# A change to a kernel

A Trainium2 kernel in raw Bass. Each change is traced through the code before it is run; then its result is given, and at the end why.

## The reference

~~~python
import numpy as np
import jax
import jax.numpy as jnp
def _softmax(x, axis=-1):
    return jax.nn.softmax(x, axis=axis)
def _gelu(x):
    return jax.nn.gelu(x, approximate=True)
def _silu(x):
    return jax.nn.silu(x)
def _sigmoid(x):
    return jax.nn.sigmoid(x)
def _layernorm(x, axis=-1, eps=1e-05):
    m = jnp.mean(x, axis=axis, keepdims=True)
    v = jnp.var(x, axis=axis, keepdims=True)
    return (x - m) / jnp.sqrt(v + eps)
def _scatter_add(tgt, idx, src, axis=0):
    return tgt.at[idx].add(src)
def _segment_sum(src, seg, n):
    return jax.ops.segment_sum(src, seg, n)
kernel_name = 'mk_adj_preln_d2_adj_r2_8fb99b'
def setup_inputs(seed: int=0):
    np.random.seed(seed)
    _w = jnp.asarray
    def _rec_inputs():
        import jax
        import jax.numpy as jnp
        _gk = jax.random.key(seed)
        x = -0.0005963 + 1.001 * jax.random.normal(jax.random.fold_in(_gk, 1), (2048, 256), jnp.float32)
        _a = jax.random.bernoulli(jax.random.fold_in(_gk, 2), 0.0078125, (2048, 2048))
        _af = _a.astype(jnp.float32)
        adj = _af
        return (x, adj)
    x, adj = _rec_inputs()
    def _L0_gnn_setup():
        import jax, jax.numpy as jnp
        import numpy as np
        N = 3072
        D_IN = 256
        D_OUT = 256
        DENSITY = 0.005
        key = jax.random.key(seed)
        ks = jax.random.split(key, 12)
        x = jax.random.normal(ks[0], (N, D_IN), dtype=jnp.float32)
        adj_a = (jax.random.uniform(ks[1], (N, N)) < DENSITY).astype(jnp.float32)
        adj_b = (jax.random.uniform(ks[2], (N, N)) < DENSITY).astype(jnp.float32)
        W_sa = jax.random.normal(ks[3], (D_IN, D_OUT), dtype=jnp.float32) * (1.414 / np.sqrt(D_IN + D_OUT))
        a_sa = jax.random.normal(ks[4], (1, 2 * D_OUT), dtype=jnp.float32) * (1.414 / np.sqrt(1 + 2 * D_OUT))
        stdv = 1.0 / np.sqrt(D_OUT)
        W_gcnb = jax.random.uniform(ks[5], (D_IN, D_OUT), minval=-stdv, maxval=stdv, dtype=jnp.float32)
        b_gcnb = jax.random.uniform(ks[6], (D_OUT,), minval=-stdv, maxval=stdv, dtype=jnp.float32)
        s = 1.0 / np.sqrt(2 * D_IN)
        Wa = jax.random.uniform(ks[7], (1, 2 * D_IN), minval=-s, maxval=s, dtype=jnp.float32)
        ba = jax.random.uniform(ks[8], (1,), minval=-s, maxval=s, dtype=jnp.float32)
        Wb = jax.random.uniform(ks[9], (1, 2 * D_IN), minval=-s, maxval=s, dtype=jnp.float32)
        bb = jax.random.uniform(ks[10], (1,), minval=-s, maxval=s, dtype=jnp.float32)
        return {'x': x, 'adj_a': adj_a, 'adj_b': adj_b, 'W_sa': W_sa, 'a_sa': a_sa, 'W_gcnb': W_gcnb, 'b_gcnb': b_gcnb, 'Wa': Wa, 'ba': ba, 'Wb': Wb, 'bb': bb}
    _L0_gnn_all = _L0_gnn_setup()
    _L0_gnn_in = {k: v for k, v in _L0_gnn_all.items() if k in ('W_sa', 'a_sa', 'W_gcnb', 'b_gcnb', 'Wa', 'ba', 'Wb', 'bb')}
    del _L0_gnn_all
    def _L1_gnn_setup():
        import jax, jax.numpy as jnp
        import numpy as np
        N = 4096
        D_IN = 256
        D_OUT = 256
        NEG_BIG = -9000000000000000.0
        key = jax.random.key(seed)
        kx, ka, kw, kb, kn, ke = jax.random.split(key, 6)
        x = jax.random.normal(kx, (N, D_IN), dtype=jnp.float32)
        adj = (jax.random.uniform(ka, (N, N)) > 0.9).astype(jnp.float32)
        stdv = 1.0 / np.sqrt(D_OUT)
        weight = jax.random.uniform(kw, (D_IN, D_OUT), minval=-stdv, maxval=stdv, dtype=jnp.float32)
        bias = jax.random.uniform(kb, (D_OUT,), minval=-stdv, maxval=stdv, dtype=jnp.float32)
        node_w = jax.random.uniform(kn, (D_IN, 1), minval=-1.0, maxval=1.0, dtype=jnp.float32)
        stdv_e = 1.0 / np.sqrt(D_IN)
        edge_w = jax.random.uniform(ke, (D_IN, D_IN), minval=-stdv_e, maxval=stdv_e, dtype=jnp.float32)
        return {'x': x, 'adj': adj, 'weight': weight, 'bias': bias, 'node_w': node_w, 'edge_w': edge_w}
    _L1_gnn_all = _L1_gnn_setup()
    _L1_gnn_in = {k: v for k, v in _L1_gnn_all.items() if k in ('weight', 'bias', 'node_w', 'edge_w')}
    del _L1_gnn_all
    return {'x': x, 'adj': adj, 'L0_gnn_W_sa': _L0_gnn_in['W_sa'], 'L0_gnn_a_sa': _L0_gnn_in['a_sa'], 'L0_gnn_W_gcnb': _L0_gnn_in['W_gcnb'], 'L0_gnn_b_gcnb': _L0_gnn_in['b_gcnb'], 'L0_gnn_Wa': _L0_gnn_in['Wa'], 'L0_gnn_ba': _L0_gnn_in['ba'], 'L0_gnn_Wb': _L0_gnn_in['Wb'], 'L0_gnn_bb': _L0_gnn_in['bb'], 'L1_gnn_weight': _L1_gnn_in['weight'], 'L1_gnn_bias': _L1_gnn_in['bias'], 'L1_gnn_node_w': _L1_gnn_in['node_w'], 'L1_gnn_edge_w': _L1_gnn_in['edge_w']}
def reference(x, adj, L0_gnn_W_sa, L0_gnn_a_sa, L0_gnn_W_gcnb, L0_gnn_b_gcnb, L0_gnn_Wa, L0_gnn_ba, L0_gnn_Wb, L0_gnn_bb, L1_gnn_weight, L1_gnn_bias, L1_gnn_node_w, L1_gnn_edge_w):
    import jax
    import jax.numpy as jnp
    def _L0_gnn_ref(x, adj_a, adj_b, W_sa, a_sa, W_gcnb, b_gcnb, Wa, ba, Wb, bb):
        import jax, jax.numpy as jnp
        import numpy as np
        N = 3072
        D_IN = 256
        D_OUT = 256
        DENSITY = 0.005
        type_sum_a = adj_a @ x
        type_sum_b = adj_b @ x
        attn_a = jax.nn.sigmoid(jnp.concatenate([type_sum_a, x], axis=1) @ Wa.T + ba)
        attn_b = jax.nn.sigmoid(jnp.concatenate([type_sum_b, x], axis=1) @ Wb.T + bb)
        h = x @ W_sa
        Hd = h.shape[1]
        s_left = h @ a_sa[0, :Hd]
        s_right = h @ a_sa[0, Hd:]
        scores = s_left[:, None] + s_right[None, :]
        e = jnp.where(adj_a != 0, jnp.exp(-jax.nn.leaky_relu(scores, 0.01)), 0.0)
        attn = e / (jnp.sum(e, axis=1, keepdims=True) + 1e-05)
        x_a = attn @ h
        x_b = adj_b @ (x @ W_gcnb) + b_gcnb
        return jax.nn.sigmoid(attn_a * x_a + attn_b * x_b)
    def _L1_gnn_ref(x, adj, weight, bias, node_w, edge_w):
        import jax, jax.numpy as jnp
        import numpy as np
        N = 4096
        D_IN = 256
        D_OUT = 256
        NEG_BIG = -9000000000000000.0
        node_att = jax.nn.softmax(x @ node_w, axis=0)
        h = x @ edge_w
        e = h @ h.T
        e = jnp.where(adj > 0, e, NEG_BIG)
        edge_att = jax.nn.softmax(e, axis=1)
        combined_att = node_att * edge_att
        support = x @ weight
        output = adj * combined_att @ support
        return output + bias
    h = jnp.maximum(_layernorm(x, axis=-1), 0.0)
    x = x + _L0_gnn_ref(h, adj, adj, L0_gnn_W_sa, L0_gnn_a_sa, L0_gnn_W_gcnb, L0_gnn_b_gcnb, L0_gnn_Wa, L0_gnn_ba, L0_gnn_Wb, L0_gnn_bb)
    h = jnp.maximum(_layernorm(x, axis=-1), 0.0)
    x = x + _L1_gnn_ref(h, adj, L1_gnn_weight, L1_gnn_bias, L1_gnn_node_w, L1_gnn_edge_w)
    return x
_drawn_inputs = setup_inputs
def setup_inputs(seed=0):
    import zlib
    import numpy as np
    out = dict(_drawn_inputs(seed))
    spreads = {}
    factors = {'L0_gnn_W_sa': 3.599,
     'L0_gnn_a_sa': 61.982,
     'L0_gnn_b_gcnb': 26.481,
     'L0_gnn_Wa': 4.31,
     'L1_gnn_weight': 8.0,
     'L1_gnn_node_w': 8.0,
     'L1_gnn_edge_w': 8.0}
    for name, (base, spread) in spreads.items():
        noise = np.random.default_rng([zlib.crc32(name.encode()), seed]).standard_normal(out[name].shape)
        drawn = base * np.exp(spread * noise) if base else spread * noise
        out[name] = jnp.asarray(drawn.astype(out[name].dtype))
    for name, factor in factors.items():
        out[name] = (out[name] * factor).astype(out[name].dtype)
    return out
~~~

## The kernel

This version passes the check below. Parts that the changes do not touch are left out, as marked.

~~~python
import concourse.bass as bass
from concourse import mybir
from contextlib import ExitStack
def build_two_graph_blocks(nc: bass.Bass, x, adj, adj_t, W_sa, a_sa, W_gcnb, b_gcnb, Wa, ba, Wb, bb,
                           weight, bias, node_w, edge_w, out):
    f32, f32r = mybir.dt.float32, mybir.dt.float32r
    ALU = mybir.AluOpType
    ACT = mybir.ActivationFunctionType
    AX = mybir.AxisListType
    RED = bass.bass_isa.ReduceOp
    P = 128
    N, D = x.shape
    KD = D // P
    NT = N // P
    GT = 4
    GN = GT * P
    NG = N // GN
    PAIRS = NT // 2
    EW = 4
    ER = 4
    ZR = 3
    DX = D + 2
    DE = D + 4
    GCN_AFTER = [2, 4, 6, 7]
    SLOPE = 0.01
    NEG_BIG = 9.0e15
    F32_MAX = 3.0e38
    EPS_LN, EPS_ATT = 1e-5, 1e-5
    ctx = ExitStack()
    with ctx:
        def sb(name, shape, dt=f32, on=ctx):
            return on.enter_context(nc.sbuf_tensor(name, shape, dt))
        def sem(name):
            return ctx.enter_context(nc.semaphore(name))
        x_sb = sb("x_sb", [P, NT, D])
        z_sb = sb("z_sb", [P, ZR, GT, D])
        stage_hi = sb("stage_hi", [P, 2, KD, GN], f32r)
        stage_lo = sb("stage_lo", [P, 2, KD, GN], f32r)
        ident = sb("ident", [P, P])
        stats = sb("stats", [P, NT, 6])
# ... lines 41 to 47 left out
        wait_cell = sb("wait_cell", [P, 1])
        l0 = ExitStack()
        with l0:
            ab_hi = sb("ab_hi", [P, NT, 2, DE], f32r, l0)
            ab_lo = sb("ab_lo", [P, NT, 2, DE], f32r, l0)
            adj_ring = sb("adj_ring", [P, NT, GN], f32r, l0)
            e_hi = sb("e_hi", [P, ER, 2, GN], f32r, l0)
            e_lo = sb("e_lo", [P, ER, 2, GN], f32r, l0)
            sl_bc = sb("sl_bc", [P, N], f32, l0)
            s_right = sb("s_right", [P, NT], f32, l0)
            gate_x = sb("gate_x", [P, NT, 2], f32, l0)
            gate_z = sb("gate_z", [P, GT, 2], f32, l0)
            gate_t = sb("gate_t", [P, GT, 2], f32, l0)
            gate = sb("gate", [P, GT, 2], f32, l0)
            mv_block = sb("mv_block", [P, GT, 2], f32, l0)
            e_sum = sb("e_sum", [P, GT], f32, l0)
            e_rsum = sb("e_rsum", [P, GT], f32, l0)
            coef_a = sb("coef_a", [P, GT], f32, l0)
            yb, ya = z_sb[:, 0, :, :], z_sb[:, 2, :, :]
            y_end = z_sb[:, NG % ZR, :, :]
            w0 = ExitStack()
            with w0:
                w0_raw = sb("w0_raw", [P, KD, 2, DE], f32, w0)
                a_bc = sb("a_bc", [P, 2 * D], f32, w0)
                w0_hi = sb("w0_hi", [P, KD, 2, DE], f32r, w0)
                w0_lo = sb("w0_lo", [P, KD, 2, DE], f32r, w0)
                u_left = sb("u_left", [P, KD], f32, w0)
                ul_hi = sb("ul_hi", [P, KD, P], f32r, w0)
                ul_lo = sb("ul_lo", [P, KD, P], f32r, w0)
                u_junk = z_sb[:, 2, :, :]
            ew = sb("ew", [P, EW, 2, GN], f32, l0)
        hh_hi = sb("hh_hi", [P, KD, N], f32r)
        hh_lo = sb("hh_lo", [P, KD, N], f32r)
# ... lines 81 to 106 left out
        ps = ctx.enter_context(nc.psum_tensor("ps", [P, 8, GN], f32))
# ... lines 108 to 115 left out
        rstd_ready = sem("rstd_ready")
        u_ready, wsplit_hi, wsplit = sem("u_ready"), sem("wsplit_hi"), sem("wsplit")
        z_ready = sem("z_ready")
        tr_done = sem("tr_done")
        sthi_ready, stlo_ready = sem("sthi_ready"), sem("stlo_ready")
        g_done, g_hi, g_lo = sem("g_done"), sem("g_hi"), sem("g_lo")
        sl_done, sl_ready = sem("sl_done"), sem("sl_ready")
        sr_ready, gx_ready, ab_ready = sem("sr_ready"), sem("gx_ready"), sem("ab_ready")
        adj_loaded = [sem(f"adj_loaded{g}") for g in range(4)]
        adj_pe = sem("adj_pe")
        ew_s, ew_z, ew_x, ew_m = sem("ew_s"), sem("ew_z"), sem("ew_x"), sem("ew_m")
        ehi_ready = sem("ehi_ready")
        elo_ready = sem("elo_ready")
        e_used = sem("e_used")
        xb_free, xa_free = sem("xb_free"), sem("xa_free")
        gz_ready, gt_ready, gate_ready = sem("gz_ready"), sem("gt_ready"), sem("gate_ready")
        yb_ready, esum_ready, ersum_ready, coef_ready = (sem("yb_ready"), sem("esum_ready"),
                                                         sem("ersum_ready"), sem("coef_ready"))
        y_ready, yt_ready, x1_ready = sem("y_ready"), sem("yt_ready"), sem("x1_ready")
        x1_kept, mvb_ready = sem("x1_kept"), sem("mvb_ready")
# ... lines 136 to 157 left out
        def z_rows(n):
            if n < NG + 2:
                return z_sb[:, n % ZR, :, :]
            return em[:, n % 2, 0:GT * D].rearrange("p (t d) -> p t d", t=GT)
        def kview(w):
            return w.rearrange("(k p) c -> p k c", p=P)
        def three_products(pe_out, lhs_hi, lhs_lo, rhs_hi, rhs_lo):
            terms = [(lhs_hi, rhs_hi), (lhs_hi, rhs_lo), (lhs_lo, rhs_hi)]
            for n, (a, b) in enumerate(terms):
                for k in range(KD):
                    last = nc.tensor.matmul(pe_out, a(k), b(k), start=(n == 0 and k == 0),
                                            stop=(n == 2 and k == KD - 1))
            return last
        block = ctx.enter_context(nc.Block())
        @block.sync
        def _(sp):
            for g in range(NG):
                sp.dma_start(x_sb[:, g * GT:(g + 1) * GT, :], xg[g]).then_inc(x_loaded[g], 16)
                if g == 0:
                    sp.dma_start(w0_raw[:, :, 0, 0:D], kview(W_sa)).then_inc(w0_loaded, 16)
                    sp.dma_start(a_bc[:, :], a_sa[0].partition_broadcast(P)).then_inc(w0_loaded, 16)
                    sp.dma_start(w0_raw[:, :, 1, 0:D], kview(W_gcnb)).then_inc(w0_loaded, 16)
            sp.dma_start(bgc_bc[:, :], b_gcnb.partition_broadcast(P)).then_inc(vec_loaded, 16)
            sp.dma_start(bias_bc[:, :], bias.partition_broadcast(P)).then_inc(vec_loaded, 16)
            sp.dma_start(gate_bias[:, 0:1], ba.partition_broadcast(P)).then_inc(vec_loaded, 16)
            sp.dma_start(gate_bias[:, 1:2], bb.partition_broadcast(P)).then_inc(vec_loaded, 16)
            sp.dma_start(w1_raw[:, :, 0:D], kview(edge_w)).then_inc(w1_loaded, 16)
            sp.dma_start(w1_raw[:, :, D:2 * D], kview(weight)).then_inc(w1_loaded, 16)
            sp.dma_start(w1_raw[:, :, 2 * D:2 * D + 1], kview(node_w),
                         allow_slow_non_contiguous=True).then_inc(w1_loaded, 16)
            sp.wait_ge(e_used, ER + NG * PAIRS)
            sp.wait_ge(x1_kept, NG)
            for t in range(2):
                sp.dma_start(mask[:, t, :], adj_v[t]).then_inc(mask_loaded[t], 16)
            with sp.Fori(0, NT // 2 - 1) as i:
                for s in range(2):
                    sp.wait_ge(em_ready, i * 4 + 2 * s + 2)
# ... lines 195 to 201 left out
            for s in range(2):
                sp.wait_ge(out_stored[s], 16 * (NT // 2))
        @block.gpsimd
        def _(pool):
            def load_adj_quarter(b, q):
                pool.dma_start(adj_ring[:, q * 4:(q + 1) * 4, :],
                               adjt_v[q][:, :, bass.ds(b * GN, GN)]).then_inc(adj_loaded[q], 16)
            nc.gpsimd.memset(ident[:, :], 0.0).then_inc(ident_z, 1)
            nc.gpsimd.memset(minus_half[:, :], -0.5)
            nc.gpsimd.memset(w0_raw[:, :, 0, D:DX], 0.0)
            nc.gpsimd.memset(w0_raw[:, :, 0, DX + 1:DE], 0.0)
            nc.gpsimd.memset(w1_raw[:, :, 2 * D + 1:2 * D + 2], 0.0)
            pool.wait_ge(ident_z, 1)
            nc.gpsimd.affine_select(out=ident[:, :], in_=ident[:, :], compare_op=ALU.not_equal, fill=1.0, base=0,
                                    pattern=[[-1, P]], channel_multiplier=1).then_inc(consts_ready, 1)
            def group_rstd(n):
                g = n % NG
                sl = slice(g * GT, (g + 1) * GT)
                pool.wait_ge(mv_ready, GT * (n + 1))
                if n >= NG:
                    pool.wait_ge(z_ready, g + 1)
                nc.gpsimd.tensor_scalar(rstd[:, sl], mean_var[:, sl, 1], EPS_LN, None, ALU.add).then_inc(ve_ready, 1)
                pool.wait_ge(ve_ready, n + 1)
                nc.gpsimd.tensor_tensor(rstd[:, sl], rstd[:, sl], minus_half[:, sl], ALU.pow
                                        ).then_inc(rstd_ready, 1)
            for g in range(NG):
                group_rstd(g)
                load_adj_quarter(0, g)
            with pool.Fori(1, NG) as b:
                for q in range(4):
                    pool.wait_ge(adj_pe, b * 4 + (q + 1 - 4))
                    pool.wait_ge(ew_m, b * PAIRS + (2 * q + 2 - PAIRS))
                    load_adj_quarter(b, q)
            for g in range(NG):
                group_rstd(NG + g)
            pool.wait_ge(vec_loaded, 64)
            nc.gpsimd.tensor_scalar(bias_bc[:, :], bias_bc[:, :], 0.5, None, ALU.add).then_inc(xbias_ready, 1)
            pool.wait_ge(xbias_ready, 1)
            for g in range(NG):
                xs = x_sb[:, g * GT:(g + 1) * GT, :]
                pool.wait_ge(z_ready, NG + g + 1)
                if g == NG - 1:
                    pool.wait_ge(x1_kept, NG)
                nc.gpsimd.tensor_tensor(xs, xs, bias_bc[:, :].unsqueeze(1).broadcast_to([P, GT, D]), ALU.add
                                        ).then_inc(xbias_ready, 1)
            def stage_row(i, s):
                nc.gpsimd.tensor_copy(hs_hi[:, s, :, :], hh_hi[:, :, bass.ds(i * P, P)].bitcast(f32))
                nc.gpsimd.tensor_copy(hs_lo[:, s, :, :], hh_lo[:, :, bass.ds(i * P, P)].bitcast(f32)
                                      ).then_inc(hs_ready, 1)
            pool.wait_ge(h1_hi, 2 * NG)
# ... lines 252 to 254 left out
            pool.wait_ge(vmax_s, 1)
            nc.gpsimd.partition_all_reduce(v_gmax[:, :], v_max[:, :], P, RED.max).then_inc(vgmax_s, 1)
            pool.wait_ge(vexp_s, 1)
            nc.gpsimd.partition_all_reduce(v_gsum[:, :], v_sum[:, :], P, RED.add).then_inc(vgsum_s, 1)
            with pool.Fori(2, NT // 2) as i:
                for s in range(2):
                    pool.wait_ge(e_done, i * 4 + (2 * s + 2 - 4))
                    stage_row(i * 2 + s, s)
        @block.scalar
        def _(act):
            def relu_stage(n):
                act.wait_ge(tr_done, n + 1)
                if 2 <= n < NG + 2:
                    act.wait_ge(g_done, GT * min(n - 1, NG))
                if n >= NG + 2:
                    act.wait_ge(s1_done, GT * (n - NG - 1))
                tb = 0 if n < NG else 4
                nc.scalar.activation(stage_hi[:, n % 2, :, :], ps[:, tb:tb + 2, :], ACT.Relu).then_inc(sthi_ready, 1)
            for side in range(2):
                for c, w in enumerate((Wa, Wb)):
                    col = D + 2 * side + c
                    act.dma_start(w0_raw[:, :, 1, col:col + 1],
                                  w[0:1, side * D:(side + 1) * D].rearrange("o (k p) -> p k o", p=P),
                                  allow_slow_non_contiguous=True).then_inc(cols_loaded, 16)
            act.wait_ge(consts_ready, 1)
            act.wait_ge(cols_loaded, 4 * 16)
            act.wait_ge(w0_loaded, 3 * 16)
            act.wait_ge(u_ready, 2 * KD)
            nc.scalar.copy(ul_hi[:, :, :], u_left[:, :].unsqueeze(2).broadcast_to([P, KD, P]))
            nc.scalar.copy(w0_hi[:, :, :, :], w0_raw[:, :, :, :]).then_inc(wsplit_hi, 1)
            relu_stage(0)
            for g in range(NG):
                act.wait_ge(sl_done, g + 1)
                nc.scalar.copy(sl_bc[:, g * GN:(g + 1) * GN], ps[:, 6 + g % 2, :]).then_inc(sl_ready, 1)
                for t in range(GT):
                    if t == 2 and g + 1 < NG:
                        relu_stage(g + 1)
                    j = g * GT + t
                    act.wait_ge(g_done, j + 1)
                    b0 = 2 + 2 * (j % 2)
                    nc.scalar.copy(ab_hi[:, j, :, :], ps[:, b0:b0 + 2, 0:DE]).then_inc(g_hi, 1)
            def score_sum(b, p):
                if p >= PAIRS:
                    b, p = b + 1, p - PAIRS
                for h in range(2):
                    last = nc.scalar.activation(ew[:, p % EW, h, :], sl_bc[:, bass.ds(b * GN, GN)], ACT.Identity,
                                                bias=s_right[:, 2 * p + h:2 * p + h + 1])
                last.then_inc(ew_s, 1)
            def score_exp(b, p):
                act.wait_ge(ew_z, b * PAIRS + p + 1)
                w = ew[:, p % EW, :, :]
                nc.scalar.activation(w, w, ACT.Exp, scale=-1.0).then_inc(ew_x, 1)
            def score_hi(b, p):
                act.wait_ge(ew_m, b * PAIRS + p + 1)
                act.wait_ge(e_used, b * PAIRS + p + 1)
                nc.scalar.copy(e_hi[:, p % ER, :, :], ew[:, p % EW, :, :]).then_inc(ehi_ready, 1)
            def score_block(b, first, last):
                for p in range(PAIRS):
                    if not last or p + 2 < PAIRS:
                        if not first or p + 2 >= EW:
                            act.wait_ge(elo_ready, b * PAIRS + p + 3)
                        score_exp(b, p + 1)
                        score_sum(b, p + 2)
                    elif p + 1 < PAIRS:
                        score_exp(b, p + 1)
                    if p == ER - 1 and not first:
                        attention_part(b - 1, ya)
                    score_hi(b, p)
                    if p == 4:
                        if not first:
                            y_tanh(b - 1, ya)
                        act.wait_ge(gz_ready, b + 1)
                        nc.scalar.activation(gate_t[:, :, :], gate_z[:, :, :], ACT.Tanh, scale=0.5
                                             ).then_inc(gt_ready, 1)
                    if p == 6 and not first:
                        keep_x1(b - 1, ya)
            def attention_part(b, y):
                act.wait_ge(coef_ready, b + 1)
                for t in range(GT):
                    last = nc.scalar.activation(y[:, t, :], ps[:, t, 0:D], ACT.Copy, scale=coef_a[:, t:t + 1])
                last.then_inc(xa_free, 1)
            def y_tanh(b, y):
                act.wait_ge(y_ready, b + 1)
                nc.scalar.activation(y, y, ACT.Tanh, scale=0.5).then_inc(yt_ready, 1)
            def keep_x1(b, y):
                act.wait_ge(x1_ready, b + 1)
                nc.scalar.copy(x_sb[:, bass.ds(b * GT, GT), :], y).then_inc(x1_kept, 1)
            act.wait_ge(sr_ready, 1)
            act.wait_ge(sl_ready, NG)
            score_sum(0, 0)
            score_sum(0, 1)
            score_exp(0, 0)
            score_block(0, True, False)
            with act.Fori(1, NG - 1) as b:
                score_block(b, False, False)
            score_block(NG - 1, False, True)
            relu_stage(NG)
            act.wait_ge(w1_loaded, 48)
            nc.scalar.copy(w1_hi[:, :, :], w1_raw[:, :, :]).then_inc(w1_hi_s, 1)
            act.wait_ge(tr_done, NG + 1)
            attention_part(NG - 1, y_end)
            for g in range(NG):
                for m in range(KD):
                    n = g * KD + m
                    act.wait_ge(h1_done, n + 1)
                    nc.scalar.copy(hh_hi[:, m, g * GN:(g + 1) * GN], ps[:, 6 + m, :]).then_inc(h1_hi, 1)
                if g < NG - 1:
                    relu_stage(NG + g + 1)
# ... lines 363 to 370 left out
            def make_mask(s, n):
                act.wait_ge(mask_loaded[s], n)
                nc.scalar.activation(mask[:, s, :], mask[:, s, :], ACT.Copy, bias=-NEG_BIG, scale=NEG_BIG
                                     ).then_inc(mask_ready, 1)
            def exp_row(i, s):
                act.wait_ge(nmax_ready, i + 1)
                nc.scalar.activation(em[:, s, :], em[:, s, :], ACT.Exp, bias=neg_max[:, s:s + 1],
                                     accum_out=row_sum[:, s:s + 1]).then_inc(p_ready, 1)
            def transposed_hi(i, s, q):
                act.wait_ge(t_done, i * 4 + q + 1)
                nc.scalar.copy(pt_hi[:, s, 4 * q:4 * q + 4, :],
                               ps[:, 4 + q % 2, :].rearrange("p (t c) -> p t c", t=4)).then_inc(pthi_ready, 1)
# ... lines 383 to 400 left out
        def _(dve):
# ... lines 402 to 405 left out
            def group_stats(g):
                dve.wait_ge(x_loaded[g], 16)
                for j in range(g * GT, (g + 1) * GT):
                    nc.vector.bn_stats(stats[:, j, :], x_sb[:, j, :]).then_inc(stats_d, 1)
                for j in range(g * GT, (g + 1) * GT):
                    dve.wait_ge(stats_d, j + 1)
                    nc.vector.bn_aggr(mean_var[:, j, :], stats[:, j, :]).then_inc(mv_ready, 1)
            def normalise(n):
                g = n % NG
                rows = y_end if n == 2 * NG - 1 else x_sb[:, g * GT:(g + 1) * GT, :]
                dve.wait_ge(rstd_ready, n + 1)
                if ZR <= n < NG + 2:
                    dve.wait_ge(tr_done, n - ZR + 1)
                for t in range(GT):
                    j = g * GT + t
                    last = nc.vector.tensor_scalar(z_rows(n)[:, t, :], rows[:, t, :], mean_var[:, j, 0:1],
                                                   rstd[:, j:j + 1], ALU.subtract, ALU.mult)
                last.then_inc(z_ready, 1)
            def relu_stage_lo(n):
                dve.wait_ge(sthi_ready, n + 1)
                tb = 0 if n < NG else 4
                nc.vector.scalar_tensor_tensor(out=stage_lo[:, n % 2, :, :], in0=ps[:, tb:tb + 2, :], scalar=0.0,
                                               in1=stage_hi[:, n % 2, :, :].bitcast(f32), op0=ALU.max,
                                               op1=ALU.subtract).then_inc(stlo_ready, 1)
            def score_weights():
                dve.wait_ge(w0_loaded, 3 * 16)
                for k in range(KD):
                    for side, dst in enumerate((u_left[:, k:k + 1], w0_raw[:, k, 0, DX:DX + 1])):
                        nc.vector.tensor_tensor_reduce(out=u_junk[:, 2 * k + side, :], in0=w0_raw[:, k, 0, 0:D],
                                                       in1=a_bc[:, side * D:(side + 1) * D], scale=1.0, scalar=0.0,
                                                       op0=ALU.mult, op1=ALU.add, accum_out=dst).then_inc(u_ready, 1)
            def split_weights_lo():
                dve.wait_ge(u_ready, 2 * KD)
                ul_b = u_left[:, :].unsqueeze(2).broadcast_to([P, KD, P])
                dve.wait_ge(wsplit_hi, 1)
                nc.vector.tensor_tensor(ul_lo[:, :, :], ul_b, ul_hi[:, :, :].bitcast(f32), ALU.subtract)
                nc.vector.tensor_tensor(w0_lo[:, :, :, :], w0_raw[:, :, :, :], w0_hi[:, :, :, :].bitcast(f32),
                                        ALU.subtract).then_inc(wsplit, 1)
            group_stats(0)
            score_weights()
            normalise(0)
            split_weights_lo()
# ... lines 448 to 451 left out
            for g in range(NG):
                for t in range(GT):
# ... lines 454 to 456 left out
                    dve.wait_ge(g_hi, j + 1)
                    b0 = 2 + 2 * (j % 2)
                    nc.vector.tensor_tensor(ab_lo[:, j, :, :], ps[:, b0:b0 + 2, 0:DE],
                                            ab_hi[:, j, :, :].bitcast(f32), ALU.subtract).then_inc(g_lo, 1)
                    if t == 2 and g + 2 < NG:
                        normalise(g + 2)
                    if t == 3 and g + 3 < NG:
                        group_stats(g + 3)
            dve.wait_ge(g_lo, NT)
            nc.vector.tensor_tensor(s_right[:, :], ab_hi[:, :, 0, DX].bitcast(f32), ab_lo[:, :, 0, DX].bitcast(f32),
                                    ALU.add).then_inc(sr_ready, 1)
            nc.vector.tensor_tensor(gate_x[:, :, :], ab_hi[:, :, 1, DX:DE].bitcast(f32),
                                    ab_lo[:, :, 1, DX:DE].bitcast(f32), ALU.add).then_inc(gx_ready, 1)
            nc.vector.memset(ab_hi[:, :, 0, D:D + 1].bitcast(f32), 1.0).then_inc(ab_ready, 1)
            dve.wait_ge(vec_loaded, 64)
            dve.wait_ge(gx_ready, 1)
            nc.vector.tensor_tensor(gate_x[:, :, :], gate_x[:, :, :],
                                    gate_bias[:, :].unsqueeze(1).broadcast_to([P, NT, 2]), ALU.add
                                    ).then_inc(ab_ready, 1)
            dve.wait_ge(ab_ready, 2)
            def leaky_relu(b, p):
                if p >= PAIRS:
                    b, p = b + 1, p - PAIRS
                dve.wait_ge(ew_s, b * PAIRS + p + 1)
                w = ew[:, p % EW, :, :]
                nc.vector.scalar_tensor_tensor(out=w, in0=w, scalar=SLOPE, in1=w, op0=ALU.mult, op1=ALU.max
                                               ).then_inc(ew_z, 1)
            def mask_pair(b, p):
                if p >= PAIRS:
                    b, p = b + 1, p - PAIRS
                if p % 2 == 0:
                    dve.wait_ge(adj_loaded[p // 2], b * 16 + 16)
                dve.wait_ge(ew_x, b * PAIRS + p + 1)
                w = ew[:, p % EW, :, :]
                nc.vector.scalar_tensor_tensor(out=w, in0=w, scalar=F32_MAX,
                                               in1=adj_ring[:, 2 * p:2 * p + 2, :].bitcast(f32), op0=ALU.min,
                                               op1=ALU.mult).then_inc(ew_m, 1)
            def score_lo(b, p):
                dve.wait_ge(ehi_ready, b * PAIRS + p + 1)
                nc.vector.tensor_tensor(e_lo[:, p % ER, :, :], ew[:, p % EW, :, :],
                                        e_hi[:, p % ER, :, :].bitcast(f32), ALU.subtract).then_inc(elo_ready, 1)
            def read_gcn(b):
                dve.wait_ge(adj_pe, b * 4 + 4)
                nc.vector.tensor_tensor(gate_z[:, :, :], ps[:, 4:8, D:DX], gate_x[:, bass.ds(b * GT, GT), :], ALU.add
                                        ).then_inc(gz_ready, 1)
                nc.vector.tensor_tensor(yb, ps[:, 4:8, 0:D], bgc_bc[:, :].unsqueeze(1).broadcast_to([P, GT, D]),
                                        ALU.add).then_inc(xb_free, 1)
            def make_gates(b):
                dve.wait_ge(gt_ready, b + 1)
                nc.vector.tensor_scalar(gate[:, :, :], gate_t[:, :, :], 0.5, 0.5, ALU.mult, ALU.add
                                        ).then_inc(gate_ready, 1)
            def attention_coefs(b):
                dve.wait_ge(e_used, b * PAIRS + (ER + PAIRS))
                dve.wait_ge(gate_ready, b + 1)
                nc.vector.tensor_scalar(e_sum[:, :], ps[:, 0:4, D], EPS_ATT, None, ALU.add).then_inc(esum_ready, 1)
                dve.wait_ge(esum_ready, b + 1)
                nc.vector.reciprocal(e_rsum[:, :], e_sum[:, :]).then_inc(ersum_ready, 1)
                dve.wait_ge(ersum_ready, b + 1)
                nc.vector.tensor_tensor(coef_a[:, :], e_rsum[:, :], gate[:, :, 0], ALU.mult).then_inc(coef_ready, 1)
            def make_y(b, y):
                dve.wait_ge(xa_free, b + 2)
                for t in range(GT):
                    last = nc.vector.scalar_tensor_tensor(out=y[:, t, :], in0=yb[:, t, :], scalar=gate[:, t, 1:2],
                                                          in1=y[:, t, :], op0=ALU.mult, op1=ALU.add)
                last.then_inc(y_ready, 1)
            def update_x(b, y):
                dve.wait_ge(yt_ready, b + 1)
                nc.vector.scalar_tensor_tensor(out=y, in0=y, scalar=0.5, in1=x_sb[:, bass.ds(b * GT, GT), :],
                                               op0=ALU.mult, op1=ALU.add).then_inc(x1_ready, 1)
            def x1_stats(b, y):
                dve.wait_ge(x1_ready, b + 1)
                for t in range(GT):
                    nc.vector.bn_stats(stats[:, t, :], y[:, t, :]).then_inc(stats_d, 1)
                dve.wait_ge(mv_ready, b * GT + NT)
                dve.wait_ge(stats_d, b * GT + (NT + GT))
                nc.vector.memset(wait_cell[:, :], 0.0)
                for t in range(GT):
                    nc.vector.bn_aggr(mv_block[:, t, :], stats[:, t, :]).then_inc(mvb_ready, 1)
                dve.wait_ge(mvb_ready, b * GT + GT)
                nc.vector.tensor_copy(mean_var[:, bass.ds(b * GT, GT), :], mv_block[:, :, :]).then_inc(mv_ready, GT)
            def score_block(b, first, last):
                for p in range(PAIRS):
                    if p == ER - 1 and not first:
                        attention_coefs(b - 1)
                    if not last or p + 2 < PAIRS:
                        leaky_relu(b, p + 2)
                    if not last or p + 1 < PAIRS:
                        mask_pair(b, p + 1)
                    score_lo(b, p)
                    if p == ER - 1:
                        if not first:
                            make_y(b - 1, ya)
                            dve.wait_ge(y_ready, b)
                        read_gcn(b)
                    if p == 5 and not first:
                        update_x(b - 1, ya)
                    if p == 6:
                        make_gates(b)
                        if not first:
                            x1_stats(b - 1, ya)
                        if last:
                            normalise(NG)
            leaky_relu(0, 0)
            leaky_relu(0, 1)
            mask_pair(0, 0)
            score_block(0, True, False)
            with dve.Fori(1, NG - 1) as b:
                score_block(b, False, False)
            score_block(NG - 1, False, True)
            relu_stage_lo(NG)
            dve.wait_ge(w1_hi_s, 1)
            nc.vector.tensor_tensor(w1_lo[:, :, :], w1_raw[:, :, :], w1_hi[:, :, :].bitcast(f32), ALU.subtract
                                    ).then_inc(w1_s, 1)
            dve.wait_ge(x1_kept, NG - 1)
            normalise(NG + 1)
            attention_coefs(NG - 1)
            normalise(NG + 2)
            make_y(NG - 1, y_end)
            for g in range(NG):
                for m in range(KD):
# ... lines 577 to 579 left out
                    dve.wait_ge(h1_hi, n + 1)
                    nc.vector.tensor_tensor(hh_lo[:, m, g * GN:(g + 1) * GN], ps[:, 6 + m, :],
                                            hh_hi[:, m, g * GN:(g + 1) * GN].bitcast(f32), ALU.subtract
                                            ).then_inc(h1_lo, 1)
                if g == 0:
# ... lines 585 to 588 left out
                for t in range(GT):
# ... lines 590 to 592 left out
                    nc.vector.tensor_tensor(s_hl[:, j, 1, :], ps[:, t, 0:D], s_hl[:, j, 0, :].bitcast(f32),
                                            ALU.subtract).then_inc(s1_lo, 1)
            dve.wait_ge(s1_lo, NT)
            nc.vector.tensor_reduce(v_max[:, :], v_sb[:, :], AX.X, ALU.max).then_inc(vmax_s, 1)
            def masked_half(i, s, h):
                dve.wait_ge(e_done, i * 2 + h + 1)
                dve.wait_ge(mask_ready, i + 1)
                if not (isinstance(i, int) and i == 0 and h == 0):
                    dve.wait_ge(em_ready, i * 2 + h)
                nc.vector.memset(wait_cell[:, :], 0.0)
                nc.vector.tensor_tensor_reduce(
                    out=em[:, s, h * 1024:(h + 1) * 1024], in0=ps[:, 2 * h:2 * h + 2, :],
                    in1=mask[:, s, h * 1024:(h + 1) * 1024].rearrange("p (a b) -> p a b", a=2),
                    scale=1.0, scalar=-3.0e38, op0=ALU.add, op1=ALU.max,
                    accum_out=row_max2[:, s, h:h + 1]).then_inc(em_ready, 1)
            def row_maximum(i, s):
                dve.wait_ge(em_ready, i * 2 + 2)
                nc.vector.tensor_reduce(neg_max[:, s:s + 1], row_max2[:, s, :], AX.X, ALU.max, negate=True
                                        ).then_inc(nmax_ready, 1)
            def transposed_lo(i, s, q):
                dve.wait_ge(pthi_ready, i * 4 + q + 1)
                nc.vector.tensor_tensor(pt_lo[:, s, 4 * q:4 * q + 4, :],
                                        ps[:, 4 + q % 2, :].rearrange("p (t c) -> p t c", t=4),
                                        pt_hi[:, s, 4 * q:4 * q + 4, :].bitcast(f32), ALU.subtract
                                        ).then_inc(ptlo_ready, 1)
            def finish_row(i, s, stored):
                dve.wait_ge(p_ready, i + 1)
                nc.vector.reciprocal(row_rsum[:, s:s + 1], row_sum[:, s:s + 1]).then_inc(rr_ready, 1)
                nc.vector.tensor_scalar(row_flag[:, s:s + 1], neg_max[:, s:s + 1], 0.5 * NEG_BIG,
                                        node_att[:, bass.ds(i, 1)], ALU.is_lt, ALU.mult).then_inc(rf_ready, 1)
                dve.wait_ge(rr_ready, i + 1)
                dve.wait_ge(rf_ready, i + 1)
# ... lines 625 to 630 left out
                nc.vector.scalar_tensor_tensor(out=o_part[:, s, :], in0=ps[:, 6 + s, D:2 * D],
                                               scalar=row_coef[:, s:s + 1], in1=x_sb[:, bass.ds(i, 1), :].squeeze(1),
                                               op0=ALU.mult, op1=ALU.add).then_inc(op_ready, 1)
                dve.wait_ge(op_ready, i + 1)
                nc.vector.scalar_tensor_tensor(out=o_sb[:, s, :], in0=ps[:, 6 + s, 0:D],
                                               scalar=row_coef[:, s:s + 1], in1=o_part[:, s, :],
                                               op0=ALU.mult, op1=ALU.add).then_inc(o_ready, 1)
            def node_attention():
                dve.wait_ge(vgsum_s, 1)
                nc.vector.reciprocal(v_rsum[:, :], v_gsum[:, :]).then_inc(vr_s, 1)
                dve.wait_ge(vr_s, 1)
                nc.vector.tensor_scalar(node_att[:, :], v_exp[:, :], v_rsum[:, 0:1], None, ALU.mult
                                        ).then_inc(natt_ready, 1)
                dve.wait_ge(natt_ready, 1)
                dve.wait_ge(xbias_ready, NG + 1)
            def row_pair_step(i, s, stored):
                masked_half(i + 1, 1 - s, 0)
                transposed_lo(i, s, 0)
                transposed_lo(i, s, 1)
                masked_half(i + 1, 1 - s, 1)
                row_maximum(i + 1, 1 - s)
                transposed_lo(i, s, 2)
                transposed_lo(i, s, 3)
                if isinstance(i, int) and i == 0:
                    node_attention()
                finish_row(i, s, stored)
# ... lines 657 to 659 left out
            dve.wait_ge(vgmax_s, 1)
            nc.vector.tensor_scalar(v_ngmax[:, :], v_gmax[:, :], -1.0, None, ALU.mult).then_inc(vneg_s, 1)
            row_pair_step(0, 0, None)
            row_pair_step(1, 1, None)
# ... lines 664 to 671 left out
        def _(pe):
# ... lines 673 to 687 left out
            def stage(part, n, cols):
                return lambda k: part[:, n % 2, k, cols]
# ... lines 690 to 726 left out
            def attention_pair(b, p):
                if p == 0:
                    pe.wait_ge(xa_free, b + 1)
                pe.wait_ge(elo_ready, b * PAIRS + (EW + p + 1))
                for h in range(2):
                    j = 2 * p + h
# ... lines 733 to 791 left out
            def transpose_quarter(i, s, q, first):
                if q >= 2 or not first:
                    pe.wait_ge(ptlo_ready, i * 4 + (q - 1))
                for t in range(4):
                    last = nc.tensor.transpose(ps[:, 4 + q % 2, t * P:(t + 1) * P],
                                               em[:, s, (4 * q + t) * P:(4 * q + t + 1) * P], ident[:, :])
                last.then_inc(t_done, 1)
# ... lines 799 to 804 left out
                        def hi_product():
                            return nc.tensor.matmul(ps[:, 6 + s, :], pt_hi[:, s, j, :], s_hl[:, j, :, :],
                                                    start=(j == 0), stop=(j == NT - 1))
# ... lines 808 to 814 left out
            def row_step(i, s, first, first_o):
                if not (isinstance(i, int) and i == 0):
                    pe.wait_ge(hs_ready, i)
                score_half(i + 1, 1 - s, 0)
                pe.wait_ge(p_ready, i + 1)
                transpose_quarter(i, s, 0, first)
                transpose_quarter(i, s, 1, first)
                score_half(i + 1, 1 - s, 1)
                transpose_quarter(i, s, 2, first)
                transpose_quarter(i, s, 3, first)
                row_products(i, s, first_o)
# ... lines 826 to 838 left out
_INS = ["x", "adj", "adj_t", "L0_gnn_W_sa", "L0_gnn_a_sa", "L0_gnn_W_gcnb", "L0_gnn_b_gcnb", "L0_gnn_Wa", "L0_gnn_ba",
        "L0_gnn_Wb", "L0_gnn_bb", "L1_gnn_weight", "L1_gnn_bias", "L1_gnn_node_w", "L1_gnn_edge_w"]
def kernel(**inputs):
# ... lines 842 to 847 left out
    for name in _INS:
# ... lines 849 to 851 left out
        args.append(nc.dram_tensor(f"in_{name}_dram", a.shape, _mybir.dt.from_np(a.dtype), kind="ExternalInput").ap())
    x = arrays["in_x_dram"]
    args.append(nc.dram_tensor("out_0_dram", x.shape, _mybir.dt.from_np(x.dtype), kind="ExternalOutput").ap())
# ... lines 855 to 858 left out
~~~

## The check

Each version is built for the chip and then run in the instruction-level simulator with its race detector on. The run must end, and the outputs must be finite and agree with the reference within bounds. A version can fail by a data race, a semaphore race, a deadlock, NaN or inf, wrong values, a read of memory that it has not written, or a refusal by the build. The simulator fills memory that was never written with NaN and refuses most reads of bytes that still belong to an earlier tile.

## Change 1, to the kernel above

~~~diff
--- before.py
+++ after.py
@@ -23,8 +23,8 @@
     DE = D + 4
     GCN_AFTER = [2, 4, 6, 7]
     SLOPE = 0.01
+    EPS_MIN = 1e-30
     NEG_BIG = 9.0e15
-    F32_MAX = 3.0e38
     EPS_LN, EPS_ATT = 1e-5, 1e-5
     ctx = ExitStack()
     with ctx:
@@ -54,7 +54,10 @@
             e_hi = sb("e_hi", [P, ER, 2, GN], f32r, l0)
             e_lo = sb("e_lo", [P, ER, 2, GN], f32r, l0)
             sl_bc = sb("sl_bc", [P, N], f32, l0)
-            s_right = sb("s_right", [P, NT], f32, l0)
+            neg_right = sb("neg_right", [P, NT], f32, l0)
+            e_cap = sb("e_cap", [P, NT], f32, l0)
+            s_left = sb("s_left", [P, NT], f32, l0)
+            e_eps = sb("e_eps", [P, NT], f32, l0)
             gate_x = sb("gate_x", [P, NT, 2], f32, l0)
             gate_z = sb("gate_z", [P, GT, 2], f32, l0)
             gate_t = sb("gate_t", [P, GT, 2], f32, l0)
@@ -123,7 +126,8 @@
         sr_ready, gx_ready, ab_ready = sem("sr_ready"), sem("gx_ready"), sem("ab_ready")
         adj_loaded = [sem(f"adj_loaded{g}") for g in range(4)]
         adj_pe = sem("adj_pe")
-        ew_s, ew_z, ew_x, ew_m = sem("ew_s"), sem("ew_z"), sem("ew_x"), sem("ew_m")
+        ew_x, ew_m = sem("ew_x"), sem("ew_m")
+        eps_ready = sem("eps_ready")
         ehi_ready = sem("ehi_ready")
         elo_ready = sem("elo_ready")
         e_used = sem("e_used")
@@ -209,7 +213,6 @@
             nc.gpsimd.memset(ident[:, :], 0.0).then_inc(ident_z, 1)
             nc.gpsimd.memset(minus_half[:, :], -0.5)
             nc.gpsimd.memset(w0_raw[:, :, 0, D:DX], 0.0)
-            nc.gpsimd.memset(w0_raw[:, :, 0, DX + 1:DE], 0.0)
             nc.gpsimd.memset(w1_raw[:, :, 2 * D + 1:2 * D + 2], 0.0)
             pool.wait_ge(ident_z, 1)
             nc.gpsimd.affine_select(out=ident[:, :], in_=ident[:, :], compare_op=ALU.not_equal, fill=1.0, base=0,
@@ -279,7 +282,7 @@
             act.wait_ge(consts_ready, 1)
             act.wait_ge(cols_loaded, 4 * 16)
             act.wait_ge(w0_loaded, 3 * 16)
-            act.wait_ge(u_ready, 2 * KD)
+            act.wait_ge(u_ready, 2 * KD + 1)
             nc.scalar.copy(ul_hi[:, :, :], u_left[:, :].unsqueeze(2).broadcast_to([P, KD, P]))
             nc.scalar.copy(w0_hi[:, :, :, :], w0_raw[:, :, :, :]).then_inc(wsplit_hi, 1)
             relu_stage(0)
@@ -293,17 +296,14 @@
                     act.wait_ge(g_done, j + 1)
                     b0 = 2 + 2 * (j % 2)
                     nc.scalar.copy(ab_hi[:, j, :, :], ps[:, b0:b0 + 2, 0:DE]).then_inc(g_hi, 1)
-            def score_sum(b, p):
+            def score_exp(b, p):
                 if p >= PAIRS:
                     b, p = b + 1, p - PAIRS
                 for h in range(2):
-                    last = nc.scalar.activation(ew[:, p % EW, h, :], sl_bc[:, bass.ds(b * GN, GN)], ACT.Identity,
-                                                bias=s_right[:, 2 * p + h:2 * p + h + 1])
-                last.then_inc(ew_s, 1)
-            def score_exp(b, p):
-                act.wait_ge(ew_z, b * PAIRS + p + 1)
-                w = ew[:, p % EW, :, :]
-                nc.scalar.activation(w, w, ACT.Exp, scale=-1.0).then_inc(ew_x, 1)
+                    j = 2 * p + h
+                    last = nc.scalar.activation(ew[:, p % EW, h, :], sl_bc[:, bass.ds(b * GN, GN)], ACT.Exp,
+                                                bias=neg_right[:, j:j + 1], scale=SLOPE - 1.0)
+                last.then_inc(ew_x, 1)
             def score_hi(b, p):
                 act.wait_ge(ew_m, b * PAIRS + p + 1)
                 act.wait_ge(e_used, b * PAIRS + p + 1)
@@ -313,10 +313,7 @@
                     if not last or p + 2 < PAIRS:
                         if not first or p + 2 >= EW:
                             act.wait_ge(elo_ready, b * PAIRS + p + 3)
-                        score_exp(b, p + 1)
-                        score_sum(b, p + 2)
-                    elif p + 1 < PAIRS:
-                        score_exp(b, p + 1)
+                        score_exp(b, p + 2)
                     if p == ER - 1 and not first:
                         attention_part(b - 1, ya)
                     score_hi(b, p)
@@ -340,10 +337,11 @@
                 act.wait_ge(x1_ready, b + 1)
                 nc.scalar.copy(x_sb[:, bass.ds(b * GT, GT), :], y).then_inc(x1_kept, 1)
             act.wait_ge(sr_ready, 1)
+            nc.scalar.activation(e_cap[:, :], neg_right[:, :], ACT.Exp, scale=SLOPE).then_inc(eps_ready, 1)
+            nc.scalar.activation(e_eps[:, :], s_left[:, :], ACT.Exp, scale=SLOPE).then_inc(eps_ready, 1)
             act.wait_ge(sl_ready, NG)
-            score_sum(0, 0)
-            score_sum(0, 1)
             score_exp(0, 0)
+            score_exp(0, 1)
             score_block(0, True, False)
             with act.Fori(1, NG - 1) as b:
                 score_block(b, False, False)
@@ -434,8 +432,10 @@
                         nc.vector.tensor_tensor_reduce(out=u_junk[:, 2 * k + side, :], in0=w0_raw[:, k, 0, 0:D],
                                                        in1=a_bc[:, side * D:(side + 1) * D], scale=1.0, scalar=0.0,
                                                        op0=ALU.mult, op1=ALU.add, accum_out=dst).then_inc(u_ready, 1)
+                dve.wait_ge(u_ready, 2 * KD)
+                nc.vector.tensor_copy(w0_raw[:, :, 0, DX + 1:DX + 2], u_left[:, :].unsqueeze(2)).then_inc(u_ready, 1)
             def split_weights_lo():
-                dve.wait_ge(u_ready, 2 * KD)
+                dve.wait_ge(u_ready, 2 * KD + 1)
                 ul_b = u_left[:, :].unsqueeze(2).broadcast_to([P, KD, P])
                 dve.wait_ge(wsplit_hi, 1)
                 nc.vector.tensor_tensor(ul_lo[:, :, :], ul_b, ul_hi[:, :, :].bitcast(f32), ALU.subtract)
@@ -463,8 +463,10 @@
                     if t == 3 and g + 3 < NG:
                         group_stats(g + 3)
             dve.wait_ge(g_lo, NT)
-            nc.vector.tensor_tensor(s_right[:, :], ab_hi[:, :, 0, DX].bitcast(f32), ab_lo[:, :, 0, DX].bitcast(f32),
-                                    ALU.add).then_inc(sr_ready, 1)
+            nc.vector.scalar_tensor_tensor(out=neg_right[:, :], in0=ab_hi[:, :, 0, DX].bitcast(f32), scalar=-1.0,
+                                           in1=ab_lo[:, :, 0, DX].bitcast(f32), op0=ALU.mult, op1=ALU.subtract)
+            nc.vector.tensor_tensor(s_left[:, :], ab_hi[:, :, 0, DX + 1].bitcast(f32),
+                                    ab_lo[:, :, 0, DX + 1].bitcast(f32), ALU.add).then_inc(sr_ready, 1)
             nc.vector.tensor_tensor(gate_x[:, :, :], ab_hi[:, :, 1, DX:DE].bitcast(f32),
                                     ab_lo[:, :, 1, DX:DE].bitcast(f32), ALU.add).then_inc(gx_ready, 1)
             nc.vector.memset(ab_hi[:, :, 0, D:D + 1].bitcast(f32), 1.0).then_inc(ab_ready, 1)
@@ -474,23 +476,23 @@
                                     gate_bias[:, :].unsqueeze(1).broadcast_to([P, NT, 2]), ALU.add
                                     ).then_inc(ab_ready, 1)
             dve.wait_ge(ab_ready, 2)
-            def leaky_relu(b, p):
-                if p >= PAIRS:
-                    b, p = b + 1, p - PAIRS
-                dve.wait_ge(ew_s, b * PAIRS + p + 1)
-                w = ew[:, p % EW, :, :]
-                nc.vector.scalar_tensor_tensor(out=w, in0=w, scalar=SLOPE, in1=w, op0=ALU.mult, op1=ALU.max
-                                               ).then_inc(ew_z, 1)
+            dve.wait_ge(eps_ready, 2)
+            nc.vector.tensor_scalar(e_eps[:, :], e_eps[:, :], EPS_ATT, EPS_MIN, ALU.mult, ALU.max
+                                    ).then_inc(eps_ready, 1)
+            dve.wait_ge(eps_ready, 3)
             def mask_pair(b, p):
                 if p >= PAIRS:
                     b, p = b + 1, p - PAIRS
                 if p % 2 == 0:
                     dve.wait_ge(adj_loaded[p // 2], b * 16 + 16)
                 dve.wait_ge(ew_x, b * PAIRS + p + 1)
-                w = ew[:, p % EW, :, :]
-                nc.vector.scalar_tensor_tensor(out=w, in0=w, scalar=F32_MAX,
-                                               in1=adj_ring[:, 2 * p:2 * p + 2, :].bitcast(f32), op0=ALU.min,
-                                               op1=ALU.mult).then_inc(ew_m, 1)
+                for h in range(2):
+                    j = 2 * p + h
+                    w = ew[:, p % EW, h, :]
+                    last = nc.vector.scalar_tensor_tensor(out=w, in0=w, scalar=e_cap[:, j:j + 1],
+                                                          in1=adj_ring[:, j, :].bitcast(f32), op0=ALU.min,
+                                                          op1=ALU.mult)
+                last.then_inc(ew_m, 1)
             def score_lo(b, p):
                 dve.wait_ge(ehi_ready, b * PAIRS + p + 1)
                 nc.vector.tensor_tensor(e_lo[:, p % ER, :, :], ew[:, p % EW, :, :],
@@ -508,7 +510,8 @@
             def attention_coefs(b):
                 dve.wait_ge(e_used, b * PAIRS + (ER + PAIRS))
                 dve.wait_ge(gate_ready, b + 1)
-                nc.vector.tensor_scalar(e_sum[:, :], ps[:, 0:4, D], EPS_ATT, None, ALU.add).then_inc(esum_ready, 1)
+                nc.vector.tensor_tensor(e_sum[:, :], ps[:, 0:4, D], e_eps[:, bass.ds(b * GT, GT)], ALU.add
+                                        ).then_inc(esum_ready, 1)
                 dve.wait_ge(esum_ready, b + 1)
                 nc.vector.reciprocal(e_rsum[:, :], e_sum[:, :]).then_inc(ersum_ready, 1)
                 dve.wait_ge(ersum_ready, b + 1)
@@ -538,8 +541,6 @@
                 for p in range(PAIRS):
                     if p == ER - 1 and not first:
                         attention_coefs(b - 1)
-                    if not last or p + 2 < PAIRS:
-                        leaky_relu(b, p + 2)
                     if not last or p + 1 < PAIRS:
                         mask_pair(b, p + 1)
                     score_lo(b, p)
@@ -556,8 +557,6 @@
                             x1_stats(b - 1, ya)
                         if last:
                             normalise(NG)
-            leaky_relu(0, 0)
-            leaky_relu(0, 1)
             mask_pair(0, 0)
             score_block(0, True, False)
             with dve.Fori(1, NG - 1) as b:
~~~

### Trace

1. Diff, in order.
- Constants: `EPS_MIN` added, `F32_MAX` removed.
- SBUF: `s_right` replaced by `neg_right`, with `e_cap`, `s_left` and `e_eps` added, each [128,16] fp32.
- Semaphores: `ew_s` and `ew_z` removed, `eps_ready` added.
- Pool: memset of `w0_raw[:, :, 0, DX + 1:DE]` removed.
- Scalar engine: `u_ready` wait 4 -> 5; `score_sum` and `score_exp` merged into a biased, scaled Exp; `score_block` issues only `score_exp(b, p + 2)`; two small Exps fill `e_cap` and `e_eps`.
- Vector engine: `u_left` copied into `w0_raw` column DX+1; `neg_right` and `s_left` built; `e_eps` scaled and clamped; `leaky_relu` removed; `mask_pair` split into two ops with an `e_cap` scalar; `e_sum` adds `e_eps` instead of a constant.

2. Algebra. The reference weight is exp(-max(s, 0.01s)) = min(exp(-s), exp(-0.01s)), with s = l + r. Multiplying by exp(0.01 l) gives min(exp(-0.99 l - r), exp(-0.01 r)). The new Exp uses `scale=SLOPE - 1.0` = -0.99 on `sl_bc` and bias `neg_right` = -r, which is the first term. `e_cap` = exp(0.01 * -r) is the second. The denominator must then carry 1e-5 * exp(0.01 l), which is `e_eps`. The factor depends only on the destination node, so it cancels in the ratio. The formula agrees with the reference.

3. Is `e_eps` indexed by the right node? `ps[:, 0:4, D]` holds destination tile b*4+t on partitions. `s_left[:, j]` comes from `ab` tile j, the same node tile, and the slice is `bass.ds(b * GT, GT)`: b=0 gives 0..3, b=3 gives 12..15. Both operands are [128,4]. One is in PSUM and one in SBUF, and the Trainium skill's PSUM page allows a VectorE instruction one PSUM tensor input.

4. Who writes `w0_raw[:, :, 0, :]` now? D = 256, DX = 258, DE = 260. DMA writes 0..255, Pool writes 256..257, the reduce writes 258, and the new copy writes 259. The removed memset covered only 259, so nothing is left unwritten. Copy shapes are [128,2,1] on both sides. It waits for `u_ready` 4, which is all four reduces, then raises it to 5. ACT and `split_weights_lo` wait for 5 before reading column 259. The only increments are 4 + 1, so the waits are reachable.

5. Does a nonzero column 259 disturb other readers? Column 258 already held the right score. Printed readers of the attention banks take 0:D and D; `read_gcn` reads the other half of `ab`, at banks 4 to 7, D:DX. `attention_pair` is partly left out, but a column outside these has no printed consumer. Its matmul output there would be unread.

6. New statistics. `neg_right` = (hi * -1) - lo = -(hi + lo); `s_left` = hi + lo. Both follow `g_lo` = NT, which follows the `ab_hi` copies through each `g_hi` wait. `sr_ready` is attached to the second op, while `neg_right` is written by the first. Is the first covered? The VectorE page says a held or unheld next op is still in one pipeline flushed in order; the PSUM page calls the VectorE queue strict FIFO. The increment is therefore behind both ops, and no vector reader follows without a cross-engine round trip.

7. `eps_ready`. ACT, after `sr_ready` 1, increments twice. The vector engine waits for 2, updates `e_eps` in place, increments, and waits for 3. The third increment cannot happen before the first two have been seen, so no other increments can meet either wait. `e_cap` is complete at 2, before any `mask_pair`. ACT needs nothing from the vector engine between `sr_ready` and these Exps, so there is no cycle.

8. `ew` slots, EW = 4. The printed consumer `attention_pair` waits for `elo_ready` b*8 + 4 + p + 1, so the counter carries an offset of 4. In `score_block`, `score_exp(b, p + 2)` overwrites the slot of pair p-2; the wait b*8+p+3 is 4 + (pairs through p-2). First block p=0,1: slots 2,3, untouched, no wait. p=2: wait 5, pair 0 finished. Middle, b=1 p=0: wait 11 = 4+7, pairs through global 6, whose slot 2 is reused by pair 10. p=6 wraps to (b+1, 0). Last block: pairs reach 7 at p=5, then no more. `score_lo` of a pair follows its `score_hi`, so every reader is covered.

9. Do the waits still progress without `ew_s` and `ew_z`? ACT primes pairs 0 and 1 and the vector engine primes mask 0. At p, the vector engine needs `ew_x` through p+1, issued by ACT at p-1; ACT then needs `ew_m` for p, given by the vector engine at p-1. ACT's `elo_ready` need lags by two. At p=3 `attention_coefs` comes before the vector engine's mask 4, while ACT issues Exp 5 and then waits for `coef_ready`. The chain from `e_used` of block b-1 depends only on completed pairs. At the last p=6 and 7, ACT only does `score_hi`. Counts balance at 32 for `ew_x` and `ew_m`.

10. `mask_pair` halves. Each is [128,512]; j = 2p+h selects `adj_ring` slot and `e_cap` column. Quarter p//2 holds slots 4(p//2)..+3, covering both j, and is waited for at even p. `ew_m` is on the second half only; the queue is FIFO, so Pool's adjacency reload and ACT's `score_hi` come behind both. Scalar is a [P,1] fp32 SBUF operand, which the skill's scalar-operand page allows; all inputs start at partition 0.

11. Overflow. With these factors l and r have spreads around 150, so -0.99 l - r passes 88 often, and Exp gives inf in `ew`. The old order took the leaky step first and rarely, if ever, overflowed. Does inf survive? The op does `min` with `e_cap` before multiplying by adjacency, so inf becomes the cap, never inf * 0. `e_cap` is exp of about ±6 and is finite; `score_hi` and `score_lo` read only after `ew_m`. The values leaving `ew` are finite. The stated check requires finite outputs; a monitor on intermediates would be a different matter.

12. Denominator: `e_eps` is about 1e-5 times exp(±6), far above `EPS_MIN`, so the clamp does not bite. A row with no neighbour gives 0 over a positive number.

13. Overlay and space. `l0` grows by 192 bytes, shifting `gate_*`, `coef_a`, the w0 block and `ew`. `ew` over the w0 weights is still ordered by `sr_ready` and `sl_ready`. Layer 0 sums from printed tensors to about 203 KB plus unseen ones, while the SBUF page gives about 213 KB. Lines 41 to 47 and 81 to 106 are left out, so the exact total and later overlays cannot be formed.

14. Weighing. No printed line yields a race, cycle or unwritten read, and the algebra holds. The riskiest new access is the unbounded Exp into `ew`, closed by `op0=ALU.min` with `e_cap` before `op1=ALU.mult`. Remaining doubt lies in that transient inf and in the unseen layout. The forecast is a pass.

Verdict before the run: it passes the check (chance of passing: 77 in 100).

### Result

The version produced NaN or inf.

~~~text
NonfiniteError: dt.float32@sl_bc_set:[[2048, 128], [1, 512]]_acted has 12974 nonfinite elements, 19.7967529296875%
~~~

## Trying a fix

The message names an activation output read from `sl_bc`, a [128, 512] view: 12974 of 65536 values are nonfinite, 19.8 per cent. Only the merged Exp in `score_exp` fits. Its argument, -0.99 l - r, has no upper bound and passes 88 with these factors. `mask_pair` caps the value with `e_cap` only afterwards, so step 11's inf is real and is refused at its write. The old `leaky_relu` bounded the argument first. A repair must bound it before Exp. Since the weight equals exp(-0.01 r) * exp(-0.99 max(l + r, 0)), a Relu on the scalar engine does so without the vector round trip. `e_cap` then becomes a factor, and `neg_right` becomes +r. Exp rereads Relu's output, so a semaphore must order them.

~~~diff
--- before.py
+++ after.py
@@ -55,5 +55,5 @@
             e_lo = sb("e_lo", [P, ER, 2, GN], f32r, l0)
             sl_bc = sb("sl_bc", [P, N], f32, l0)
-            neg_right = sb("neg_right", [P, NT], f32, l0)
+            s_right = sb("s_right", [P, NT], f32, l0)
             e_cap = sb("e_cap", [P, NT], f32, l0)
             s_left = sb("s_left", [P, NT], f32, l0)
@@ -127,5 +127,5 @@
         adj_loaded = [sem(f"adj_loaded{g}") for g in range(4)]
         adj_pe = sem("adj_pe")
-        ew_x, ew_m = sem("ew_x"), sem("ew_m")
+        ew_s, ew_x, ew_m = sem("ew_s"), sem("ew_x"), sem("ew_m")
         eps_ready = sem("eps_ready")
         ehi_ready = sem("ehi_ready")
@@ -302,7 +302,10 @@
                 for h in range(2):
                     j = 2 * p + h
-                    last = nc.scalar.activation(ew[:, p % EW, h, :], sl_bc[:, bass.ds(b * GN, GN)], ACT.Exp,
-                                                bias=neg_right[:, j:j + 1], scale=SLOPE - 1.0)
-                last.then_inc(ew_x, 1)
+                    last = nc.scalar.activation(ew[:, p % EW, h, :], sl_bc[:, bass.ds(b * GN, GN)], ACT.Relu,
+                                                bias=s_right[:, j:j + 1])
+                last.then_inc(ew_s, 1)
+                act.wait_ge(ew_s, b * PAIRS + p + 1)
+                w = ew[:, p % EW, :, :]
+                nc.scalar.activation(w, w, ACT.Exp, scale=SLOPE - 1.0).then_inc(ew_x, 1)
             def score_hi(b, p):
                 act.wait_ge(ew_m, b * PAIRS + p + 1)
@@ -338,5 +341,5 @@
                 nc.scalar.copy(x_sb[:, bass.ds(b * GT, GT), :], y).then_inc(x1_kept, 1)
             act.wait_ge(sr_ready, 1)
-            nc.scalar.activation(e_cap[:, :], neg_right[:, :], ACT.Exp, scale=SLOPE).then_inc(eps_ready, 1)
+            nc.scalar.activation(e_cap[:, :], s_right[:, :], ACT.Exp, scale=-SLOPE).then_inc(eps_ready, 1)
             nc.scalar.activation(e_eps[:, :], s_left[:, :], ACT.Exp, scale=SLOPE).then_inc(eps_ready, 1)
             act.wait_ge(sl_ready, NG)
@@ -464,6 +467,6 @@
                         group_stats(g + 3)
             dve.wait_ge(g_lo, NT)
-            nc.vector.scalar_tensor_tensor(out=neg_right[:, :], in0=ab_hi[:, :, 0, DX].bitcast(f32), scalar=-1.0,
-                                           in1=ab_lo[:, :, 0, DX].bitcast(f32), op0=ALU.mult, op1=ALU.subtract)
+            nc.vector.tensor_tensor(s_right[:, :], ab_hi[:, :, 0, DX].bitcast(f32),
+                                    ab_lo[:, :, 0, DX].bitcast(f32), ALU.add)
             nc.vector.tensor_tensor(s_left[:, :], ab_hi[:, :, 0, DX + 1].bitcast(f32),
                                     ab_lo[:, :, 0, DX + 1].bitcast(f32), ALU.add).then_inc(sr_ready, 1)
@@ -491,5 +494,5 @@
                     w = ew[:, p % EW, h, :]
                     last = nc.vector.scalar_tensor_tensor(out=w, in0=w, scalar=e_cap[:, j:j + 1],
-                                                          in1=adj_ring[:, j, :].bitcast(f32), op0=ALU.min,
+                                                          in1=adj_ring[:, j, :].bitcast(f32), op0=ALU.mult,
                                                           op1=ALU.mult)
                 last.then_inc(ew_m, 1)
~~~

Every large Exp now takes an argument of at most 0 and gives at most 1; the two small Exps see only about ±6. The product with `e_cap` equals the intended scaled weight, so `e_eps` still matches. The new `ew_s` rises once a pair, and its wait follows that rise on the same engine, so it adds no cycle. SBUF size is unchanged. The remaining risk is a race or layout fault in the rest of the change, hidden by the early stop. Chance of passing: 85 in 100.

The patched version passed the check.

The run confirms that no nonfinite value is reported and that the whole version meets the bounds; it was not run on a chip. The patch cures the fault by bounding the argument before Exp. The identity given before the patch holds for the weight scaled by exp(0.01 l), as in step 2, not for the reference weight itself. `leaky_relu` and its round trip stay removed, but the merged activation is given up: each pair takes two Relus and one Exp, where the kernel before the change took two Identity activations and one Exp, and the scalar engine waits on `ew_s` between them. No hunk was tested alone.

## Why change 1 failed

The rule comes from the check, which lists NaN or inf as a failure in its own right, and from the message, which names one activation's result: an activation's result must be finite when written, whatever a later instruction makes of it. The first passing kernel applied the leaky `max` before Exp, leaving about 0.01|s| as the largest argument. On a chip, by the code, an inf would meet `min` with a finite cap before the adjacency multiply (not run).

The trace in hindsight. Step 11 saw the inf and set it aside. It wrote "Exp gives inf in `ew`", then closed on "The stated check requires finite outputs; a monitor on intermediates would be a different matter". That was assumed: the printed check lists NaN or inf as a failure apart from the demand for finite outputs. Step 14 named the same transient inf as the riskiest access and wrongly called it closed by `op0=ALU.min`. The "around 150" spread was stated without derivation, and the message's fraction for one instruction does not establish it.

Step 6 misreports its source on the flush. The Trainium skill's VectorE page says that a next op that is not held starts earlier, and that the DRAIN is not a data-visibility fence for a later read on the same engine. The conclusion of step 6, that the increment on the second op also covers the first, was not what failed. The first passing kernel relies on it too: the op that writes `ul_lo` carries no increment, and the next op raises `wsplit`. The patched version does the same with `s_right` and `sr_ready`.

The slot and wait counts in steps 8 and 9 agree with the printed lines, but the increments behind the offset of 4 in `elo_ready` are in left-out lines. Step 9 is wrong that the scalar engine only does `score_hi` at p=6 of the last block: `keep_x1(b - 1, ya)` runs there as well. The change does not touch that call, and it did not cause the failure.

To carry over. When a change moves a nonlinearity such as Exp ahead of the step that bounds its argument, check the range of that one instruction's result; a later `min` does not excuse an inf where the checker tests each activation's result.
